# A change to a kernel

A Trainium2 kernel in Tile for eight cores. Each change is traced through the code before it is run; then its result is given, and at the end why.

## The inputs

From the reference program:

~~~python
kernel_name = 'mk_flamingo_gated_d1_seqx_r8_923132'
~~~

The reference program's inputs, by name, type and shape, before any split over the cores:

~~~text
x: bfloat16 [32, 64, 512]
ctx_4096: bfloat16 [32, 64, 512]
mask_1x1xSxS2_ff0: bfloat16 [1, 1, 64, 64]
g_xattn: bfloat16 [1]
g_ffn: bfloat16 [1]
L0_xattn_Wq: bfloat16 [4096, 512]
L0_xattn_Wk: bfloat16 [1024, 512]
L0_xattn_Wv: bfloat16 [1024, 512]
L0_xattn_Wo: bfloat16 [512, 4096]
L0_xattn_q_norm_w: bfloat16 [128]
L0_xattn_k_norm_w: bfloat16 [128]
L0_ffn_gate_w: bfloat16 [16, 512]
L0_ffn_w_gate_up: bfloat16 [16, 256, 512]
L0_ffn_w_down: bfloat16 [16, 512, 128]
L0_ffn_shared_w_gate_up: bfloat16 [1024, 512]
L0_ffn_shared_w_down: bfloat16 [512, 512]
~~~

## The kernel

This version passes the check below.

~~~python
from concourse import mybir
from concourse.masks import make_identity
import concourse.bass as bass
from concourse.libnrt import ArmIdentity
from concourse.kernels.custom_comms.operand import get_peer_info
BF = mybir.dt.bfloat16
F32 = mybir.dt.float32
FH = mybir.dt.float16
ALU = mybir.AluOpType
ACT = mybir.ActivationFunctionType
AX = mybir.AxisListType
PSUM = bass.MemoryType.PSUM
def input_shard_spec():
    C = ("core_a", "core_b", "hbm")
    return {
        "x": (C, None, None),
        "ctx_4096": (C, None, None),
        "L0_xattn_Wq": (C, None),
        "L0_xattn_Wv": (C, None),
        "L0_xattn_Wo": (None, C),
        "L0_ffn_w_gate_up": (C, None, None),
        "L0_ffn_w_down": (C, None, None),
        "L0_ffn_shared_w_gate_up": (C, None),
        "L0_ffn_shared_w_down": (C, None),
    }
def kernel(tc, ins, outs):
    nc = tc.nc
    out = outs[0]
    x, ctx = ins["x"], ins["ctx_4096"]
    Wq, Wk, Wv, Wo = (ins["L0_xattn_" + n] for n in ("Wq", "Wk", "Wv", "Wo"))
    GU, DN = ins["L0_ffn_w_gate_up"], ins["L0_ffn_w_down"]
    SGU, SD, GW = ins["L0_ffn_shared_w_gate_up"], ins["L0_ffn_shared_w_down"], ins["L0_ffn_gate_w"]
    mask = ins["mask_1x1xSxS2_ff0"]
    groups = [list(range(8))]
    NG = 8
    with (
        tc.sbuf_pool(name="per", bufs=1) as per,
        tc.sbuf_pool(name="wk", bufs=2) as wk,
        tc.tile_pool(name="psA", bufs=2, space=PSUM) as psA,
        tc.tile_pool(name="psB", bufs=1, space=PSUM) as psB,
    ):
        early_cm = tc.sbuf_pool(name="early", bufs=1)
        early = early_cm.__enter__()
        ctx_n = early.tile([128, 2, 512], BF, name="ctx_n")
        x_n = per.tile([128, 2, 512], BF, name="x_n")
        wq_n = early.tile([128, 4, 512], BF, name="wq_n")
        wk_n = early.tile([128, 8, 512], BF, name="wk_n")
        wv_n = early.tile([128, 512], BF, name="wv_n")
        wo_n = early.tile([128, 4, 512], BF, name="wo_n")
        gu_n = early.tile([128, 4, 512], BF, name="gu_n")
        dn_n = early.tile([128, 2, 4, 128], BF, name="dn_n")
        sgu_n = early.tile([128, 512], BF, name="sgu_n")
        sd_n = early.tile([64, 512], BF, name="sd_n")
        gw_n = early.tile([16, 512], BF, name="gw_n")
        maskt = per.tile([128, 64], BF, name="maskt")
        nw = per.tile([128, 2], BF, name="nw")
        gts = per.tile([128, 2], BF, name="gts")
        ctx_r = ctx[:, :, :].rearrange("(t b) s d -> (b s) t d", b=2)
        x_r = x[:, :, :].rearrange("(t b) s d -> (b s) t d", b=2)
        wk_r = Wk[:, :].rearrange("(a p) f -> p a f", p=128)
        nc.sync.dma_start(out=wq_n[:], in_=Wq[:, :].rearrange("(a p) f -> p a f", p=128))
        nc.scalar.dma_start(out=ctx_n[:], in_=ctx_r)
        nc.sync.dma_start(out=wk_n[:, 0:4, :], in_=wk_r[:, 0:4, :])
        nc.scalar.dma_start(out=x_n[:], in_=x_r)
        nc.sync.dma_start(out=wk_n[:, 4:8, :], in_=wk_r[:, 4:8, :])
        nc.sync.dma_start(out=wv_n[:], in_=Wv[:, :])
        ET = mybir.EngineType
        order_cm = tc.manual_schedule(engines={ET.PE, ET.Activation, ET.DVE, ET.Pool})
        order_cm.__enter__()
        ident = per.tile([128, 128], BF, name="ident")
        make_identity(nc, ident[:])
        ones1 = per.tile([128, 1], BF, name="ones1")
        nc.vector.memset(ones1[:], 1.0)
        mhalf = per.tile([128, 8], F32, name="mhalf")
        nc.vector.memset(mhalf[:], -0.5)
        identh = per.tile([128, 128], FH, name="identh")
        nc.vector.tensor_copy(out=identh[:], in_=ident[:])
        sel = per.tile([16, 16, 128], FH, name="sel")
        nc.vector.tensor_copy(out=sel[:], in_=ident[0:16, 0:16].unsqueeze(2).broadcast_to([16, 16, 128]))
        iota = per.tile([128, 16], F32, name="iota")
        nc.gpsimd.iota(iota[:], [[1, 16]], base=0, channel_multiplier=0, allow_small_or_imprecise_dtypes=True)
        ptz = [per.tile([128, 2, 4, 128], FH, name=f"ptz{i}") for i in range(2)]
        rot = [0]
        inatt = []
        def big(shape, dt, name):
            if inatt:
                return psB.tile(shape, dt, name=name, tag="op", bufs=2)
            rot[0] = (rot[0] + 1) % 6
            if rot[0] < 2:
                return psA.tile(shape, dt, name=name, tag="big")
            if rot[0] < 4:
                return psB.tile(shape, dt, name=name, tag="op", bufs=2)
            return psB.tile(shape, dt, name=name, tag=("sp", "pt")[rot[0] - 4])
        def evac(out_ap, in_ap, eng):
            if eng == "v":
                return nc.vector.tensor_copy(out=out_ap, in_=in_ap)
            return nc.scalar.copy(out=out_ap, in_=in_ap)
        def tr4(dst, src, eng, dt=BF, rows=128):
            ps = big([128, 4, rows], dt, "ps_tr")
            for kb in range(4):
                nc.tensor.transpose(ps[:, kb, :], src[:, kb * 128:(kb + 1) * 128], (ident if dt == BF else identh)[0:rows, 0:rows])
            return evac(dst, ps[:], eng)
        def tr8(T, col, srcs, eng, dt=BF):
            ps = big([128, 2, 4, 128], dt, "ps_tr")
            for a in range(2):
                for kb in range(4):
                    nc.tensor.transpose(ps[:, a, kb, :], srcs[a][:, kb * 128:(kb + 1) * 128], (ident if dt == BF else identh)[:])
            return evac(T[:, :, col:col + 256].rearrange("p k (a f) -> p a k f", f=128), ps[:], eng)
        wq_t = [early.tile([128, 4, 256], BF, name=f"wq_t{h}") for h in range(2)]
        wo_t = [early.tile([128, 2, 512], BF, name=f"wo_t{h}") for h in range(2)]
        wv_t = early.tile([128, 4, 128], BF, name="wv_t")
        gu_t = per.tile([128, 4, 512], BF, name="gu_t")
        m_t = per.tile([128, 1792], BF, name="m_t")
        wq_all = [per.tile([128, 8, 4, 256], BF, name=f"wq_all{h}") for h in range(2)]
        wo_all = [per.tile([128, 8, 2, 512], BF, name=f"wo_all{h}") for h in range(2)]
        wkT = early.tile([128, 4, 1024], BF, name="wkT")
        wvT = early.tile([128, 8, 4, 128], BF, name="wvT")
        ctxT = early.tile([128, 4, 256], BF, name="ctxT")
        xT = per.tile([128, 4, 256], FH, name="xT")
        gT = per.tile([128, 4, 16], BF, name="gT")
        def gather(cc, dst, src, sem):
            return cc.remote_dma_broadcast_einops(dst, src, remote_sem=sem, repeat="R p f -> S p R f")
        def prep_wq(h):
            for a in range(2):
                g = tr4(wq_t[h][:, :, a * 128:(a + 1) * 128], wq_n[:, 2 * h + a, :], "vs"[a])
            return g
        def prep_wo(h):
            for j in range(2):
                ps = big([128, 4, 128], BF, "ps_wo")
                for a in range(4):
                    nc.tensor.transpose(ps[:, a, :], wo_n[:, a, (2 * h + j) * 128:(2 * h + j + 1) * 128], ident[:])
                evac(wo_t[h][:, j, :], ps[:].rearrange("p a f -> p (a f)"), "vs"[j])
        def after(load, dep):
            tc.add_manual_dep(load.ins, dep.ins.name, mybir.DependencyInfo(mybir.DependencyClass.Sync, mybir.DependencyReason.DATA), reason="dma queue order")
        cc_cm = tc.collective(replica_groups=groups, shared_outs=[wq_all[0][:], wq_all[1][:], wo_all[0][:], wo_all[1][:], wvT[:]], sems=5)
        cc = cc_cm.__enter__()
        def send(i, dst, src):
            inc = gather(cc, dst, src, cc.sems[i])
            cc.wait_inc(cc.sems[i], inc, acquire=[dst])
        def send_wq(h):
            send((0, 2)[h], wq_all[h][:].rearrange("p r k f -> p r (k f)"), wq_t[h][:].rearrange("p k f -> p (k f)"))
        def send_wo(h):
            send(3 + h, wo_all[h][:].rearrange("p r h f -> p r (h f)"), wo_t[h][:].rearrange("p h f -> p (h f)"))
        prep_wq(0)
        send_wq(0)
        gate0 = prep_wq(1)
        d = nc.sync.dma_start(out=wo_n[:], in_=Wo[:, :].rearrange("(a p) f -> p a f", p=128))
        after(d, gate0)
        mask2 = mask[:, :, :, :].rearrange("a b q k -> (a b q) k")
        for h in range(2):
            d = nc.sync.dma_start(out=maskt[h * 64:h * 64 + 64, :], in_=mask2)
            after(d, gate0)
        for i in range(2):
            nc.gpsimd.memset(ptz[i][:], 0.0)
        def ln_stats(src):
            st = wk.tile([128, 6], F32, name="st")
            mv = wk.tile([128, 2], F32, name="mv")
            rs = wk.tile([128, 1], F32, name="rs")
            nc.vector.bn_stats(out=st[:], in_=src)
            nc.vector.bn_aggr(out=mv[:], in_=st[:])
            nc.vector.tensor_scalar(out=rs[:], in0=mv[:, 1:2], scalar1=1e-5, scalar2=None, op0=ALU.add)
            nc.gpsimd.tensor_tensor(out=rs[:], in0=rs[:], in1=mhalf[:, 0:1], op=ALU.pow)
            return mv, rs
        def ln_apply(src, dst, mvrs, lo=None):
            mv, rs = mvrs
            nc.vector.tensor_scalar(out=dst, in0=src, scalar1=mv[:, 0:1], scalar2=rs[:], op0=ALU.subtract, op1=ALU.mult)
            if lo is not None:
                f = wk.tile([128, 512], F32, name="lnf")
                nc.vector.tensor_scalar(out=f[:], in0=src, scalar1=mv[:, 0:1], scalar2=rs[:], op0=ALU.subtract, op1=ALU.mult)
                nc.gpsimd.tensor_tensor(out=lo, in0=f[:], in1=dst, op=ALU.subtract)
        xh = per.tile([128, 2, 512], FH, name="xh")
        wqk = per.tile([128, 1], F32, name="wqk")
        kT = per.tile([128, 8, 256], FH, name="kT")
        v_sb = per.tile([128, 2, 1024], FH, name="v_sb")
        kh = early.tile([128, 2, 1024], FH, name="kh")
        ksq = early.tile([128, 512], F32, name="ksq")
        kss = early.tile([128, 2, 8], F32, name="kss")
        kps = {}
        def k_mm(half, t):
            hs = slice(half * 512, half * 512 + 512)
            kp = psB.tile([128, 512], F32, name="kp", tag=f"acc{t}")
            for kb in range(4):
                nc.tensor.matmul(kp[:], ctxT[:, kb, t * 128:(t + 1) * 128], wkT[:, kb, hs], start=kb == 0, stop=kb == 3)
            kps[half, t] = kp
        def k_sq(half, t):
            kp = kps[half, t]
            for g in range(4):
                nc.scalar.activation(out=ksq[:, g * 128:(g + 1) * 128], in_=kp[:, g * 128:(g + 1) * 128], func=ACT.Square, accum_out=kss[:, t, half * 4 + g:half * 4 + g + 1])
            gs = slice(half * 4, half * 4 + 4)
            nc.vector.tensor_scalar(out=kss[:, t, gs], in0=kss[:, t, gs], scalar1=1.0 / 128, scalar2=1e-5, op0=ALU.mult, op1=ALU.add)
            nc.gpsimd.tensor_tensor(out=kss[:, t, gs], in0=kss[:, t, gs], in1=mhalf[:, 0:4], op=ALU.pow)
        def k_norm(half, t):
            hs = slice(half * 512, half * 512 + 512)
            gs = slice(half * 4, half * 4 + 4)
            return nc.vector.tensor_tensor(
                out=kh[:, t, hs].rearrange("p (g f) -> p g f", f=128),
                in0=kps[half, t][:].rearrange("p (g f) -> p g f", f=128),
                in1=kss[:, t, gs].unsqueeze(2).broadcast_to([128, 4, 128]), op=ALU.mult)
        def k_tr(half, t, name="ps_k"):
            gs = slice(half * 4, half * 4 + 4)
            ps = big([128, 4, 128], FH, name)
            for g in range(4):
                nc.tensor.transpose(ps[:, g, :], kh[:, t, (half * 4 + g) * 128:(half * 4 + g + 1) * 128], identh[:])
            nc.vector.tensor_scalar(out=kT[:, gs, t * 128:(t + 1) * 128], in0=ps[:], scalar1=wqk[:], scalar2=None, op0=ALU.mult)
        tr8(ctxT, 0, [ctx_n[:, 0, :], ctx_n[:, 1, :]], "v")
        tr8(wkT, 0, [wk_n[:, 0, :], wk_n[:, 1, :]], "s")
        tr8(wkT, 256, [wk_n[:, 2, :], wk_n[:, 3, :]], "v")
        mvrs = [ln_stats(x_n[:, t, :]) for t in range(2)]
        k_mm(0, 0)
        k_sq(0, 0)
        k_mm(0, 1)
        for t in range(2):
            ln_apply(x_n[:, t, :], xh[:, t, :], mvrs[t])
        tr8(wkT, 512, [wk_n[:, 4, :], wk_n[:, 5, :]], "v")
        k_sq(0, 1)
        gate1 = k_norm(0, 0)
        tr4(wv_t[:], wv_n[:], "s")
        send(1, wvT[:].rearrange("p r k f -> p r (k f)"), wv_t[:].rearrange("p k f -> p (k f)"))
        send_wq(1)
        with nc.allow_non_contiguous_dma(reason="tiny"):
            for d in (
                nc.sync.dma_start(out=nw[:, 0:1], in_=ins["L0_xattn_q_norm_w"][:].unsqueeze(1)),
                nc.sync.dma_start(out=nw[:, 1:2], in_=ins["L0_xattn_k_norm_w"][:].unsqueeze(1)),
                nc.sync.dma_start(out=gts[:, 0:1], in_=ins["g_xattn"][:].unsqueeze(0).broadcast_to([128, 1])),
                nc.sync.dma_start(out=gts[:, 1:2], in_=ins["g_ffn"][:].unsqueeze(0).broadcast_to([128, 1])),
            ):
                after(d, gate0)
        tr8(xT, 0, [xh[:, 0, :], xh[:, 1, :]], "v", dt=FH)
        tr8(wkT, 768, [wk_n[:, 6, :], wk_n[:, 7, :]], "s")
        k_mm(1, 0)
        gate2 = k_norm(0, 1)
        for d in (
            nc.sync.dma_start(out=gu_n[:], in_=GU[:, :, :].rearrange("e (a p) f -> p (e a) f", p=128)),
            nc.sync.dma_start(out=dn_n[:], in_=DN[:, :, :].rearrange("e (a p) f -> p e a f", p=128)),
            nc.sync.dma_start(out=sgu_n[:], in_=SGU[:, :]),
            nc.sync.dma_start(out=sd_n[:], in_=SD[:, :]),
            nc.sync.dma_start(out=gw_n[:], in_=GW[:, :]),
        ):
            after(d, gate2)
        nc.vector.tensor_tensor(out=wqk[:], in0=nw[:, 0:1], in1=nw[:, 1:2], op=ALU.mult)
        k_tr(0, 0)
        k_tr(0, 1)
        k_sq(1, 0)
        k_mm(1, 1)
        k_sq(1, 1)
        k_norm(1, 0)
        k_norm(1, 1)
        def prep_ffn(part):
            if part == 0:
                for a in range(2):
                    tr8(gu_t, a * 256, [gu_n[:, 2 * a, :], gu_n[:, 2 * a + 1, :]], "vs"[a])
                return
            tr4(m_t[:, 0:512].rearrange("p (k f) -> p k f", k=4), sgu_n[:], "v")
            tr4(m_t[:, 512:768].rearrange("p (k f) -> p k f", k=4), sd_n[:], "s", rows=64)
            ps = big([128, 8, 128], BF, "ps_dn")
            for e in range(2):
                for a in range(4):
                    nc.tensor.transpose(ps[:, e * 4 + a, :], dn_n[:, e, a, :], ident[:])
            evac(m_t[:, 768:1792].rearrange("p (a f) -> p a f", a=8), ps[:], "v")
            tr4(gT[:], gw_n[:], "s", rows=16)
        def v_proj(half):
            for t in range(2):
                hs = slice(half * 512, half * 512 + 512)
                vp = psB.tile([128, 512], F32, name="vp", tag="op", bufs=2)
                for kb in range(4):
                    nc.tensor.matmul(vp[:].rearrange("p (r f) -> p r f", r=4), ctxT[:, kb, t * 128:(t + 1) * 128], wvT[:, half * 4:half * 4 + 4, kb, :], start=kb == 0, stop=kb == 3)
                evac(v_sb[:, t, hs], vp[:], "vs"[t])
        oT = per.tile([128, 32, 256], FH, name="oT")
        acc = [psB.tile([128, 512], F32, name=f"at{t}", tag=f"acc{t}") for t in range(2)]
        st_ = [dict() for _ in range(NG)]
        def hi(i):
            return i // 4, 2 * (i % 4)
        def q_mm(i, hp):
            half, s0 = hi(i)
            qp = psA.tile([128, 2, 256], F32, name="qp", tag="big")
            for j in range(2):
                for kb in range(4):
                    nc.tensor.matmul(qp[:, j, :], wq_all[half][:, s0 + hp, kb, j * 128:(j + 1) * 128], xT[:, kb, :], start=kb == 0, stop=kb == 3)
            st_[i]["qp", hp] = qp
        def q_ev(i, hp):
            d = st_[i]
            if hp == 0:
                d["q"] = wk.tile([128, 4, 4, 64], FH, name="q_sb")
                d["q2"] = wk.tile([128, 4, 4, 64], BF, name="q2")
            qv = d["qp", hp][:].rearrange("p j (b s) -> p j b s", s=64)
            qo = d["q"][:, :, hp * 2:hp * 2 + 2, :].rearrange("p b j s -> p j b s")
            (nc.vector.tensor_copy if hp else nc.scalar.copy)(out=qo, in_=qv)
        def q_sq(i, hp):
            d = st_[i]
            nc.scalar.activation(out=d["q2"][:, :, hp * 2:hp * 2 + 2, :], in_=d["q"][:, :, hp * 2:hp * 2 + 2, :], func=ACT.Square)
        def s_mm(i):
            d = st_[i]
            _, s0 = hi(i)
            d["ssq"] = ssq = psB.tile([128, 8], F32, name="ssq", tag="pt")
            d["sp"] = sp = psB.tile([128, 8, 64], F32, name="sp", tag="sp")
            for hp in range(2):
                for b in range(4):
                    n = hp * 4 + b
                    nc.tensor.matmul(ssq[:, n:n + 1], d["q2"][:, b, hp * 2:hp * 2 + 2, :].rearrange("p j s -> p (j s)"), ones1[:], start=True, stop=True)
            for hp in range(2):
                for b in range(4):
                    n = hp * 4 + b
                    nc.tensor.matmul(sp[:, n, :], d["q"][:, b, hp * 2:hp * 2 + 2, :].rearrange("p j s -> p (j s)"), kT[:, s0 + hp, b * 64:(b + 1) * 64], start=True, stop=True)
        def c_rq(i):
            d = st_[i]
            d["rq"] = rq = wk.tile([128, 8], F32, name="rq")
            nc.vector.tensor_scalar(out=rq[:], in0=d["ssq"][:], scalar1=128e-5, scalar2=None, op0=ALU.add)
            nc.gpsimd.tensor_tensor(out=rq[:], in0=rq[:], in1=mhalf[:], op=ALU.pow)
        def c_t1(i):
            d = st_[i]
            d["t1"] = t1 = wk.tile([128, 8, 64], F32, name="t1")
            nc.vector.tensor_tensor(out=t1[:], in0=d["sp"][:], in1=d["rq"][:].unsqueeze(2).broadcast_to([128, 8, 64]), op=ALU.mult)
            nc.gpsimd.tensor_tensor(out=t1[:], in0=t1[:], in1=maskt[:].unsqueeze(1).broadcast_to([128, 8, 64]), op=ALU.add)
        def c_max(i):
            d = st_[i]
            d["nm"] = nm = wk.tile([128, 8], F32, name="nm")
            nc.vector.tensor_reduce(out=nm[:], in_=d["t1"][:], axis=AX.X, op=ALU.max)
        def c_sub(i):
            d = st_[i]
            t1 = d["t1"]
            nc.gpsimd.tensor_tensor(out=t1[:], in0=t1[:], in1=d["nm"][:].unsqueeze(2).broadcast_to([128, 8, 64]), op=ALU.subtract)
        def c_exp(i):
            d = st_[i]
            d["ex"] = ex = wk.tile([128, 8, 64], FH, name="ex")
            nc.scalar.activation(out=ex[:], in_=d["t1"][:], func=ACT.Exp)
        def c_pr(i):
            d = st_[i]
            ex = d["ex"]
            sm = wk.tile([128, 8], F32, name="sm")
            nc.vector.tensor_reduce(out=sm[:], in_=ex[:], axis=AX.X, op=ALU.add)
            nc.vector.reciprocal(out=sm[:], in_=sm[:])
            d["sm"] = sm
        def c_pr2(i):
            d = st_[i]
            ex, sm = d["ex"], d["sm"]
            d["pr"] = pr = wk.tile([128, 2, 4, 64], FH, name="pr")
            nc.vector.tensor_tensor(out=pr[:].rearrange("p h b k -> p (h b) k"), in0=ex[:], in1=sm[:].unsqueeze(2).broadcast_to([128, 8, 64]), op=ALU.mult)
        def pt_mm(i):
            d = st_[i]
            pt = psB.tile([128, 2, 2, 128], FH, name="pt", tag="pt")
            for t in range(2):
                for hp in range(2):
                    nc.tensor.transpose(pt[:, t, hp, :], d["pr"][:, hp, 2 * t:2 * t + 2, :].rearrange("p b k -> p (b k)"), identh[:])
            z = ptz[i % 2]
            for half in range(2):
                pp = slice(half * 64, half * 64 + 64)
                nc.scalar.copy(
                    out=z[pp, :, :, pp],
                    in_=pt[pp].rearrange("p t hp (j s) -> p t (hp j) s", s=64))
        def pv_mm(i):
            _, s0 = hi(i)
            z = ptz[i % 2]
            for t in range(2):
                op_ = psB.tile([128, 4, 128], F32, name="op_", tag="op", bufs=2)
                for hp in range(2):
                    nc.tensor.matmul(op_[:, 2 * hp:2 * hp + 2, :], v_sb[:, t, (s0 + hp) * 128:(s0 + hp + 1) * 128], z[:, t, 2 * hp:2 * hp + 2, :], start=True, stop=True)
                st_[i]["op", t] = op_
        def o_ev(i):
            for t in range(2):
                nc.scalar.copy(out=oT[:, i * 4:i * 4 + 4, t * 128:(t + 1) * 128], in_=st_[i]["op", t][:])
        def o_mm(t, i):
            half, s0 = hi(i)
            for j in range(4):
                hd = i * 4 + j
                nc.tensor.matmul(acc[t][:], oT[:, hd, t * 128:(t + 1) * 128], wo_all[half][:, s0 + j // 2, j % 2, :], start=hd == 0, stop=hd == 31)
        late_ = {}
        def open_ffn():
            cc_cm.__exit__(None, None, None)
            early_cm.__exit__(None, None, None)
            late_["cm"] = tc.tile_pool(name="late", bufs=1, reuse_waits="tile")
            late_["p"] = late_["cm"].__enter__()
            late_["gu"] = gu_all = late_["p"].tile([128, 8, 4, 512], BF, name="gu_all")
            late_["m"] = m_all = late_["p"].tile([128, 8, 1792], BF, name="m_all")
            with tc.collective(replica_groups=groups, shared_outs=[gu_all[:], m_all[:]], sems=2, stream="ffn") as c2:
                inc2 = gather(c2, gu_all[:].rearrange("p r k f -> p r (k f)"), gu_t[:].rearrange("p k f -> p (k f)"), c2.sems[0])
                inc3 = gather(c2, m_all[:], m_t[:], c2.sems[1])
                c2.wait_inc(c2.sems[0], inc2, acquire=[gu_all[:]])
                c2.wait_inc(c2.sems[1], inc3, acquire=[m_all[:]])
        fill = {4: [(0, 0)], 5: [(0, 1)], 6: [(0, 2)], 7: [(0, 3)], 8: [(1, 0), (1, 1), (0, 4), (1, 2)], 9: [(1, 3), (0, 5)], 10: [(1, 4), (0, 6)], 11: [(0, 7), (1, 5), (1, 6), (1, 7)]}
        inatt.append(1)
        tg = per.tile([128, 2], F32, name="tg")
        for i in range(NG + 4):
            j1, j2, j3, j4 = i - 1, i - 2, i - 3, i - 4
            has = lambda j: 0 <= j < NG
            if has(j2):
                c_max(j2)
            if has(i):
                q_mm(i, 0)
                q_ev(i, 0)
                q_sq(i, 0)
            if has(j4):
                pv_mm(j4)
            if has(j3):
                c_pr(j3)
            if i == 1:
                k_tr(1, 0)
                k_tr(1, 1)
            if has(j1):
                s_mm(j1)
                c_rq(j1)
            if has(j2):
                c_sub(j2)
            if has(j3):
                c_pr2(j3)
            if has(i):
                q_mm(i, 1)
                q_ev(i, 1)
            if has(j1):
                c_t1(j1)
            if has(j4):
                o_ev(j4)
            if has(j3):
                pt_mm(j3)
            if has(i):
                q_sq(i, 1)
            if has(j2):
                c_exp(j2)
            if i == 1:
                prep_wo(0)
                prep_wo(1)
                send_wo(0)
                send_wo(1)
            if i == 1:
                v_proj(0)
            if i == 2:
                v_proj(1)
                prep_ffn(0)
                prep_ffn(1)
            if i == 3:
                nc.scalar.activation(out=tg[:], in_=gts[:], func=ACT.Tanh)
                open_ffn()
            for c in fill.get(i, ()):
                o_mm(*c)
        order_cm.__exit__(None, None, None)
        late, late_cm, gu_all, m_all = late_["p"], late_["cm"], late_["gu"], late_["m"]
        at = acc
        inatt.clear()
        x1 = late.tile([128, 2, 512], F32, name="x1")
        x2h = late.tile([128, 2, 512], FH, name="x2h")
        x2T = late.tile([128, 4, 256], FH, name="x2T")
        x2l = late.tile([128, 2, 512], FH, name="x2l")
        x2lT = late.tile([128, 4, 256], FH, name="x2lT")
        cT = late.tile([16, 256], FH, name="cT")
        for t in range(2):
            nc.vector.scalar_tensor_tensor(out=x1[:, t, :], in0=at[t][:], scalar=tg[:, 0:1], in1=x_n[:, t, :], op0=ALU.mult, op1=ALU.add)
            ln_apply(x1[:, t, :], x2h[:, t, :], ln_stats(x1[:, t, :]), x2l[:, t, :])
            ps = big([128, 4, 128], FH, "ps_x2")
            for kb in range(4):
                nc.tensor.transpose(ps[:, kb, :], x2h[:, t, kb * 128:(kb + 1) * 128], identh[:])
            evac(x2T[:, :, t * 128:(t + 1) * 128], ps[:], "s")
        for t in range(2):
            ps = big([128, 4, 128], FH, "ps_x2")
            for kb in range(4):
                nc.tensor.transpose(ps[:, kb, :], x2l[:, t, kb * 128:(kb + 1) * 128], identh[:])
            evac(x2lT[:, :, t * 128:(t + 1) * 128], ps[:], "v")
            lp = psB.tile([128, 16], F32, name="lp", tag="pt")
            for part in range(2):
                for kb in range(4):
                    nc.tensor.matmul(lp[:], (x2T, x2lT)[part][:, kb, t * 128:(t + 1) * 128], gT[:, kb, :], start=part + kb == 0, stop=part + kb == 4)
            lg = wk.tile([128, 16], F32, name="lg")
            nc.vector.tensor_copy(out=lg[:], in_=lp[:])
            mx = wk.tile([128, 8], F32, name="mx")
            ix = wk.tile([128, 8], mybir.dt.uint32, name="ix")
            ixf = wk.tile([128, 2], F32, name="ixf")
            nc.vector.max(out=mx[:], in_=lg[:])
            nc.vector.max_index(out=ix[:], in_max=mx[:], in_values=lg[:])
            nc.vector.tensor_copy(out=ixf[:], in_=ix[:, 0:2])
            dd = wk.tile([128, 1], F32, name="dd")
            nc.vector.tensor_tensor(out=dd[:], in0=mx[:, 0:1], in1=mx[:, 1:2], op=ALU.subtract)
            nc.scalar.activation(out=dd[:], in_=dd[:], func=ACT.Tanh, scale=0.5)
            w12 = wk.tile([128, 2], F32, name="w12")
            nc.vector.tensor_scalar(out=w12[:, 0:1], in0=dd[:], scalar1=0.5, scalar2=0.5, op0=ALU.mult, op1=ALU.add)
            nc.vector.tensor_scalar(out=w12[:, 1:2], in0=dd[:], scalar1=-0.5, scalar2=0.5, op0=ALU.mult, op1=ALU.add)
            c1 = wk.tile([128, 16], F32, name="c1")
            c2 = wk.tile([128, 16], F32, name="c2")
            cb = wk.tile([128, 16], FH, name="cb")
            nc.vector.tensor_scalar(out=c1[:], in0=iota[:], scalar1=ixf[:, 0:1], scalar2=w12[:, 0:1], op0=ALU.is_equal, op1=ALU.mult)
            nc.vector.tensor_scalar(out=c2[:], in0=iota[:], scalar1=ixf[:, 1:2], scalar2=w12[:, 1:2], op0=ALU.is_equal, op1=ALU.mult)
            nc.vector.tensor_tensor(out=cb[:], in0=c1[:], in1=c2[:], op=ALU.add)
            cp = psB.tile([16, 128], FH, name="cp", tag="pt")
            nc.tensor.transpose(cp[:], cb[:], identh[:])
            nc.vector.tensor_copy(out=cT[:, t * 128:(t + 1) * 128], in_=cp[:])
        yp = [psB.tile([128, 512], F32, name="yp0", tag="acc0")]
        wq_flat = [w[:].rearrange("p r k f -> p (r k f)") for w in wq_all]
        acts = wq_flat[1][:, 0:5120].rearrange("p (i t) -> p i t", t=256)
        for i in range(20):
            gp = big([128, 2, 256], F32, "gp")
            for j in range(2):
                for kb in range(4):
                    if i < 4:
                        w = m_all[:, j * 4 + i, kb * 128:(kb + 1) * 128]
                    else:
                        r, el = (i - 4) // 2, (i - 4) % 2
                        o = el * 256 + j * 128
                        w = gu_all[:, r, kb, o:o + 128]
                    nc.tensor.matmul(gp[:, j, :], w, x2T[:, kb, :], start=kb == 0, stop=kb == 3)
            sg = wk.tile([128, 256], BF, name="sg")
            nc.scalar.activation(out=sg[:], in_=gp[:, 0, :], func=ACT.Silu)
            if i < 4:
                nc.vector.tensor_tensor(out=acts[:, i, :], in0=gp[:, 1, :], in1=sg[:], op=ALU.mult)
            else:
                e = i - 4
                if e % 2 == 0:
                    cbp = big([128, 2, 256], F32, "cbp")
                    for ee in range(2):
                        nc.tensor.matmul(cbp[:, ee, :], sel[:, e + ee, :], cT[:], start=True, stop=True)
                tm = wk.tile([128, 256], BF, name="tm")
                nc.vector.tensor_tensor(out=tm[:], in0=gp[:, 1, :], in1=sg[:], op=ALU.mult)
                nc.vector.tensor_tensor(out=acts[:, i, :], in0=cbp[:, e % 2, :], in1=tm[:], op=ALU.mult)
        y_bf = wq_flat[1][:, 5120:6144].rearrange("p (t f) -> p t f", t=2)
        y_all = [wq_flat[0][:, 0:4096].rearrange("p (r f) -> p r f", r=8)] + [wq_flat[0][:, 4096 + h * 2048:6144 + h * 2048].rearrange("p (r f) -> p r f", r=8) for h in range(2)]
        out_r = out[:, :, :].rearrange("(r t b) s d -> t (b s) r d", t=2, b=2)
        def down(ps, t, c0, cn):
            for i in range(20):
                if i < 4:
                    r0, rn = c0 // 64, cn // 64
                    w = m_all[:, r0:r0 + rn, 512 + i * 64:512 + (i + 1) * 64]
                    o = ps.rearrange("p (r f) -> p r f", r=rn)
                else:
                    r, el = (i - 4) // 2, (i - 4) % 2
                    w = m_all[:, r, 768 + el * 512 + c0:768 + el * 512 + c0 + cn]
                    o = ps
                nc.tensor.matmul(o, acts[:, i, t * 128:(t + 1) * 128], w, start=i == 0, stop=i == 19)
        at_logical = {a.logical: a.pa for a in (ArmIdentity(k, n=128) for k in range(128))}
        def ship(cc, n, t, c0, cn):
            src = y_bf[:, t, c0:c0 + cn]
            for arm in tc.SwitchCoreId([ET.Pool], n=128):
                rank = arm.logical % 8
                base = arm.logical - rank
                root = at_logical[base]
                if rank:
                    peer = get_peer_info(arm.pa, root)
                    cc.remote_dma(y_all[n][:, rank, :], src, remote_sem=cc.sems[n], pid=root.pnc, routing_id=root.rid, dma_engine_mask=peer.peer_dma_mask)
                else:
                    if n == 0:
                        cc.wait_entry_barrier(synchronizes=[y_all[n]])
                    total = sum(get_peer_info(at_logical[base + r], root).peer_dma_mask.bit_count() for r in range(1, 8))
                    cc.wait_inc(cc.sems[n], total, acquire=[y_all[n]])
            nc.scalar.dma_start(out=out_r[t][:, 0, c0:c0 + cn], in_=src)
            nc.sync.dma_start(out=out_r[t][:, 1:8, c0:c0 + cn], in_=y_all[n][:, 1:8, :])
        with tc.collective(replica_groups=groups, shared_outs=y_all, sems=3, stream="out") as cc:
            down(yp[0][:], 0, 0, 512)
            nc.vector.scalar_tensor_tensor(out=y_bf[:, 0, :], in0=yp[0][:], scalar=tg[:, 1:2], in1=x1[:, 0, :], op0=ALU.mult, op1=ALU.add)
            ship(cc, 0, 0, 0, 512)
            for h in range(2):
                yh = psB.tile([128, 256], F32, name="yh", tag=("acc1", "acc0")[h])
                down(yh[:], 1, h * 256, 256)
                nc.vector.scalar_tensor_tensor(out=y_bf[:, 1, h * 256:h * 256 + 256], in0=yh[:], scalar=tg[:, 1:2], in1=x1[:, 1, h * 256:h * 256 + 256], op0=ALU.mult, op1=ALU.add)
                ship(cc, 1 + h, 1, h * 256, 256)
        late_cm.__exit__(None, None, None)
~~~

## The check

Each version is built for the chip and then run in the instruction-level simulator with its race detector on. The run must end, and the outputs must be finite and agree with the reference within bounds. A version can fail by a data race, a semaphore race, a deadlock, NaN or inf, wrong values, a read of memory that it has not written, or a refusal by the build. The simulator fills memory that was never written with NaN and refuses most reads of bytes that still belong to an earlier tile. Tile gives a tile its slot at its first write; tiles of one tag take their slots in the order in which the code first writes them, while other ready work may be reordered; a deadlock over slots is found when the kernel is built. The race detector takes semaphore waits and drains, with what follows from them, as order. Queue order serves between TensorE's matmuls and transposes, except in the row-tile case below; on another engine it does not order a compute instruction's write after an earlier compute instruction's read, whatever the distance. It also counts as data races, when nothing orders them, two engines on one PSUM bank and 32-partition quadrant, reads included; two matmuls from different row tiles of one tiling mode into one bank and quadrant; and two Pool instructions in which different Q7 cores both read or both write the same 16 partitions, the cores being counted from each operand's start partition. A wait on an engine's compute instruction covers its earlier compute instructions. Most reads of SBUF or PSUM bytes last written under another tensor's name are refused, padding included.

## Change 1, to the kernel above

~~~diff
--- before.py
+++ after.py
@@ -227,7 +227,6 @@
                 after(d, gate0)
         tr8(xT, 0, [xh[:, 0, :], xh[:, 1, :]], "v", dt=FH)
         tr8(wkT, 768, [wk_n[:, 6, :], wk_n[:, 7, :]], "s")
-        k_mm(1, 0)
         gate2 = k_norm(0, 1)
         for d in (
             nc.sync.dma_start(out=gu_n[:], in_=GU[:, :, :].rearrange("e (a p) f -> p (e a) f", p=128)),
@@ -240,11 +239,6 @@
         nc.vector.tensor_tensor(out=wqk[:], in0=nw[:, 0:1], in1=nw[:, 1:2], op=ALU.mult)
         k_tr(0, 0)
         k_tr(0, 1)
-        k_sq(1, 0)
-        k_mm(1, 1)
-        k_sq(1, 1)
-        k_norm(1, 0)
-        k_norm(1, 1)
         def prep_ffn(part):
             if part == 0:
                 for a in range(2):
@@ -376,45 +370,56 @@
                 inc3 = gather(c2, m_all[:], m_t[:], c2.sems[1])
                 c2.wait_inc(c2.sems[0], inc2, acquire=[gu_all[:]])
                 c2.wait_inc(c2.sems[1], inc3, acquire=[m_all[:]])
-        fill = {4: [(0, 0)], 5: [(0, 1)], 6: [(0, 2)], 7: [(0, 3)], 8: [(1, 0), (1, 1), (0, 4), (1, 2)], 9: [(1, 3), (0, 5)], 10: [(1, 4), (0, 6)], 11: [(0, 7), (1, 5), (1, 6), (1, 7)]}
+        fill_a = {8: [(0, 4), (1, 2)], 9: [(1, 4), (0, 5)], 10: []}
+        fill_b = {4: [(0, 0)], 5: [(0, 1)], 6: [(0, 2)], 7: [(0, 3)], 8: [(1, 3)], 9: [(0, 6)], 10: [(0, 7), (1, 5), (1, 6), (1, 7)]}
         inatt.append(1)
         tg = per.tile([128, 2], F32, name="tg")
-        for i in range(NG + 4):
-            j1, j2, j3, j4 = i - 1, i - 2, i - 3, i - 4
+        for i in range(NG + 3):
+            j1, j2, j3 = i - 1, i - 2, i - 3
             has = lambda j: 0 <= j < NG
-            if has(j2):
-                c_max(j2)
+            if has(j3):
+                c_pr(j3)
+                c_pr2(j3)
             if has(i):
                 q_mm(i, 0)
                 q_ev(i, 0)
                 q_sq(i, 0)
-            if has(j4):
-                pv_mm(j4)
-            if has(j3):
-                c_pr(j3)
+            if i == 0:
+                k_mm(1, 0)
+                k_sq(1, 0)
             if i == 1:
                 k_tr(1, 0)
                 k_tr(1, 1)
             if has(j1):
-                s_mm(j1)
+                if i < NG:
+                    s_mm(j1)
                 c_rq(j1)
             if has(j2):
+                c_max(j2)
                 c_sub(j2)
             if has(j3):
-                c_pr2(j3)
+                pt_mm(j3)
+            if has(j2):
+                c_exp(j2)
             if has(i):
                 q_mm(i, 1)
                 q_ev(i, 1)
             if has(j1):
                 c_t1(j1)
-            if has(j4):
-                o_ev(j4)
+            if i == 0:
+                k_norm(1, 0)
+                k_mm(1, 1)
+                k_sq(1, 1)
+            for c in fill_a.get(i, ()):
+                o_mm(*c)
             if has(j3):
-                pt_mm(j3)
+                pv_mm(j3)
             if has(i):
                 q_sq(i, 1)
-            if has(j2):
-                c_exp(j2)
+            if has(j3):
+                o_ev(j3)
+            if i == 0:
+                k_norm(1, 1)
             if i == 1:
                 prep_wo(0)
                 prep_wo(1)
@@ -429,31 +434,35 @@
             if i == 3:
                 nc.scalar.activation(out=tg[:], in_=gts[:], func=ACT.Tanh)
                 open_ffn()
-            for c in fill.get(i, ()):
+            for c in fill_b.get(i, ()):
                 o_mm(*c)
-        order_cm.__exit__(None, None, None)
+            if i == NG - 1:
+                s_mm(i)
+                o_mm(1, 0)
+                o_mm(1, 1)
         late, late_cm, gu_all, m_all = late_["p"], late_["cm"], late_["gu"], late_["m"]
         at = acc
         inatt.clear()
         x1 = late.tile([128, 2, 512], F32, name="x1")
-        x2h = late.tile([128, 2, 512], FH, name="x2h")
-        x2T = late.tile([128, 4, 256], FH, name="x2T")
+        x2h = xh
+        x2T = xT
         x2l = late.tile([128, 2, 512], FH, name="x2l")
         x2lT = late.tile([128, 4, 256], FH, name="x2lT")
         cT = late.tile([16, 256], FH, name="cT")
-        for t in range(2):
+        silu_warm = wk.tile([128, 1], F32, name="silu_warm")
+        nc.scalar.activation(out=silu_warm[:], in_=mhalf[:, 0:1], func=ACT.Silu)
+        def ln2_a(t):
             nc.vector.scalar_tensor_tensor(out=x1[:, t, :], in0=at[t][:], scalar=tg[:, 0:1], in1=x_n[:, t, :], op0=ALU.mult, op1=ALU.add)
-            ln_apply(x1[:, t, :], x2h[:, t, :], ln_stats(x1[:, t, :]), x2l[:, t, :])
-            ps = big([128, 4, 128], FH, "ps_x2")
-            for kb in range(4):
-                nc.tensor.transpose(ps[:, kb, :], x2h[:, t, kb * 128:(kb + 1) * 128], identh[:])
-            evac(x2T[:, :, t * 128:(t + 1) * 128], ps[:], "s")
-        for t in range(2):
-            ps = big([128, 4, 128], FH, "ps_x2")
-            for kb in range(4):
-                nc.tensor.transpose(ps[:, kb, :], x2l[:, t, kb * 128:(kb + 1) * 128], identh[:])
-            evac(x2lT[:, :, t * 128:(t + 1) * 128], ps[:], "v")
-            lp = psB.tile([128, 16], F32, name="lp", tag="pt")
+            return ln_stats(x1[:, t, :])
+        def x2_tr(t, src, dst):
+            for h in range(2):
+                ps = big([128, 2, 128], FH, "ps_x2")
+                for k in range(2):
+                    kb = 2 * h + k
+                    nc.tensor.transpose(ps[:, k, :], src[:, t, kb * 128:(kb + 1) * 128], identh[:])
+                evac(dst[:, 2 * h:2 * h + 2, t * 128:(t + 1) * 128], ps[:], "vs"[h])
+        def router_a(t):
+            lp = psB.tile([128, 16], F32, name="lp", tag=f"acc{t}")
             for part in range(2):
                 for kb in range(4):
                     nc.tensor.matmul(lp[:], (x2T, x2lT)[part][:, kb, t * 128:(t + 1) * 128], gT[:, kb, :], start=part + kb == 0, stop=part + kb == 4)
@@ -463,11 +472,11 @@
             ix = wk.tile([128, 8], mybir.dt.uint32, name="ix")
             ixf = wk.tile([128, 2], F32, name="ixf")
             nc.vector.max(out=mx[:], in_=lg[:])
-            nc.vector.max_index(out=ix[:], in_max=mx[:], in_values=lg[:])
-            nc.vector.tensor_copy(out=ixf[:], in_=ix[:, 0:2])
             dd = wk.tile([128, 1], F32, name="dd")
             nc.vector.tensor_tensor(out=dd[:], in0=mx[:, 0:1], in1=mx[:, 1:2], op=ALU.subtract)
             nc.scalar.activation(out=dd[:], in_=dd[:], func=ACT.Tanh, scale=0.5)
+            nc.vector.max_index(out=ix[:], in_max=mx[:], in_values=lg[:])
+            nc.vector.tensor_copy(out=ixf[:], in_=ix[:, 0:2])
             w12 = wk.tile([128, 2], F32, name="w12")
             nc.vector.tensor_scalar(out=w12[:, 0:1], in0=dd[:], scalar1=0.5, scalar2=0.5, op0=ALU.mult, op1=ALU.add)
             nc.vector.tensor_scalar(out=w12[:, 1:2], in0=dd[:], scalar1=-0.5, scalar2=0.5, op0=ALU.mult, op1=ALU.add)
@@ -477,14 +486,18 @@
             nc.vector.tensor_scalar(out=c1[:], in0=iota[:], scalar1=ixf[:, 0:1], scalar2=w12[:, 0:1], op0=ALU.is_equal, op1=ALU.mult)
             nc.vector.tensor_scalar(out=c2[:], in0=iota[:], scalar1=ixf[:, 1:2], scalar2=w12[:, 1:2], op0=ALU.is_equal, op1=ALU.mult)
             nc.vector.tensor_tensor(out=cb[:], in0=c1[:], in1=c2[:], op=ALU.add)
-            cp = psB.tile([16, 128], FH, name="cp", tag="pt")
+            return cb
+        def router_b(t, cb):
+            cp = psB.tile([16, 128], FH, name="cp", tag=f"acc{t}")
             nc.tensor.transpose(cp[:], cb[:], identh[:])
             nc.vector.tensor_copy(out=cT[:, t * 128:(t + 1) * 128], in_=cp[:])
-        yp = [psB.tile([128, 512], F32, name="yp0", tag="acc0")]
         wq_flat = [w[:].rearrange("p r k f -> p (r k f)") for w in wq_all]
         acts = wq_flat[1][:, 0:5120].rearrange("p (i t) -> p i t", t=256)
-        for i in range(20):
-            gp = big([128, 2, 256], F32, "gp")
+        tms, cbps = {}, {}
+        def up(i, t=None):
+            ts = slice(0, 256) if t is None else slice(t * 128, t * 128 + 128)
+            n = ts.stop - ts.start
+            gp = big([128, 2, n], F32, "gp")
             for j in range(2):
                 for kb in range(4):
                     if i < 4:
@@ -493,20 +506,48 @@
                         r, el = (i - 4) // 2, (i - 4) % 2
                         o = el * 256 + j * 128
                         w = gu_all[:, r, kb, o:o + 128]
-                    nc.tensor.matmul(gp[:, j, :], w, x2T[:, kb, :], start=kb == 0, stop=kb == 3)
-            sg = wk.tile([128, 256], BF, name="sg")
-            nc.scalar.activation(out=sg[:], in_=gp[:, 0, :], func=ACT.Silu)
-            if i < 4:
-                nc.vector.tensor_tensor(out=acts[:, i, :], in0=gp[:, 1, :], in1=sg[:], op=ALU.mult)
-            else:
-                e = i - 4
-                if e % 2 == 0:
-                    cbp = big([128, 2, 256], F32, "cbp")
-                    for ee in range(2):
-                        nc.tensor.matmul(cbp[:, ee, :], sel[:, e + ee, :], cT[:], start=True, stop=True)
-                tm = wk.tile([128, 256], BF, name="tm")
-                nc.vector.tensor_tensor(out=tm[:], in0=gp[:, 1, :], in1=sg[:], op=ALU.mult)
-                nc.vector.tensor_tensor(out=acts[:, i, :], in0=cbp[:, e % 2, :], in1=tm[:], op=ALU.mult)
+                    nc.tensor.matmul(gp[:, j, :], w, x2T[:, kb, ts], start=kb == 0, stop=kb == 3)
+            sg = wk.tile([128, 256], BF, name="sg", bufs=3)
+            if i not in tms:
+                tms[i] = acts[:, i, :] if i < 4 else wk.tile([128, 256], BF, name="tm", bufs=4)
+            nc.scalar.activation(out=sg[:, ts], in_=gp[:, 0, :], func=ACT.Silu)
+            nc.vector.tensor_tensor(out=tms[i][:, ts], in0=gp[:, 1, :], in1=sg[:, ts], op=ALU.mult)
+        def combine(i):
+            e = i - 4
+            if e % 2 == 0:
+                cbps[0] = big([128, 2, 256], F32, "cbp")
+                for ee in range(2):
+                    nc.tensor.matmul(cbps[0][:, ee, :], sel[:, e + ee, :], cT[:], start=True, stop=True)
+            nc.vector.tensor_tensor(out=acts[:, i, :], in0=cbps[0][:, e % 2, :], in1=tms[i][:], op=ALU.mult)
+        mr = ln2_a(0)
+        ln_apply(x1[:, 0, :], x2h[:, 0, :], mr, x2l[:, 0, :])
+        x2_tr(0, x2h, x2T)
+        mr = ln2_a(1)
+        for i in range(4):
+            up(i, 0)
+        x2_tr(0, x2l, x2lT)
+        ln_apply(x1[:, 1, :], x2h[:, 1, :], mr, x2l[:, 1, :])
+        cb0 = router_a(0)
+        up(4, 0)
+        x2_tr(1, x2h, x2T)
+        up(5, 0)
+        for i in range(4):
+            up(i, 1)
+        router_b(0, cb0)
+        x2_tr(1, x2l, x2lT)
+        cb1 = router_a(1)
+        up(4, 1)
+        up(5, 1)
+        up(6)
+        router_b(1, cb1)
+        combine(4)
+        combine(5)
+        up(7)
+        for i in range(6, 20):
+            combine(i)
+            if i + 2 < 20:
+                up(i + 2)
+        order_cm.__exit__(None, None, None)
         y_bf = wq_flat[1][:, 5120:6144].rearrange("p (t f) -> p t f", t=2)
         y_all = [wq_flat[0][:, 0:4096].rearrange("p (r f) -> p r f", r=8)] + [wq_flat[0][:, 4096 + h * 2048:6144 + h * 2048].rearrange("p (r f) -> p r f", r=8) for h in range(2)]
         out_r = out[:, :, :].rearrange("(r t b) s d -> t (b s) r d", t=2, b=2)
@@ -539,6 +580,7 @@
             nc.scalar.dma_start(out=out_r[t][:, 0, c0:c0 + cn], in_=src)
             nc.sync.dma_start(out=out_r[t][:, 1:8, c0:c0 + cn], in_=y_all[n][:, 1:8, :])
         with tc.collective(replica_groups=groups, shared_outs=y_all, sems=3, stream="out") as cc:
+            yp = [psB.tile([128, 512], F32, name="yp0", tag="acc0")]
             down(yp[0][:], 0, 0, 512)
             nc.vector.scalar_tensor_tensor(out=y_bf[:, 0, :], in0=yp[0][:], scalar=tg[:, 1:2], in1=x1[:, 0, :], op0=ALU.mult, op1=ALU.add)
             ship(cc, 0, 0, 0, 512)
~~~

### Trace

1. The hunks in order.
- `k_mm(1, 0)`, `k_sq(1, 0)`, `k_mm(1, 1)`, `k_sq(1, 1)` and both `k_norm(1, *)` leave the preamble (tags acc0, acc1; `kss`, `ksq`, `kh`).
- `fill` becomes `fill_a` and `fill_b`. The loop shrinks to NG+3 = 11 trips, with pv and o_ev moved one trip earlier, the k work placed at i == 0, and `s_mm(7)` at the end of trip 7.
- `order_cm.__exit__` moves past the expert loop, so the four engines keep written order there.
- `x2h = xh` and `x2T = xT`; `silu_warm` is new.
- LN2, router and up are split by token half. `lp` and `cp` go from tag pt to acc{t}.
- `sg` gets bufs=3 and `tm` bufs=4. `yp0` is created later.

2. K move: are the bytes ready, and is any reader too early? `k_mm(1,0)` takes acc0, whose holder kp(0,0) was last read by `gate1 = k_norm(0, 0)`. `k_mm(1,1)` takes acc1, whose holder kp(0,1) ended at `gate2`. wkT columns 512–1023 come from `tr8(wkT, 512…)` and `tr8(wkT, 768…)`, both before the loop. At i == 0 the order is k_mm(1,0), k_sq(1,0), k_norm(1,0), k_mm(1,1), k_sq(1,1), k_norm(1,1). Each norm follows its own square and pow. The readers `k_tr(1, 0)` and `k_tr(1, 1)` sit at i == 1. The first `s_mm` that touches kT heads 4–7 is s_mm(2) at trip 3. `kh`, `ksq` and `kss` live in early, closed at i == 3 by `open_ffn`; their last use is trip 1.

3. Is acc free for the o_mm tiles? `at0` is first written at trip 4 by o_mm(0,0), and `at1` at the end of trip 7. The kp tiles were released at trip 0. The tile() call for `acc` stands before k_mm(1,0) in the code, but a slot is given at first write, so kp(1,*) comes first.

4. Loop by hand.
- Trip 0: q_mm(0,0), k work, q_mm(0,1), q_sq(0,1).
- Trip 3: c_pr(0), c_pr2(0), q_mm(3,0), s_mm(2), c_rq(2), c_max(1), c_sub(1), pt_mm(0), c_exp(1), q_mm(3,1), c_t1(2), pv_mm(0), q_sq(3,1), o_ev(0).
- ex(0) was made by c_exp(0) at trip 2, and t1(1) by c_t1(1) at trip 2. v_sb was finished by `v_proj(1)` at trip 2. All producers are earlier.

5. Can tag pt (one slot) lock? In trip 3 the order is ssq(2) written, c_rq(2) reads it, then pt(0) is written and the ACT copies read it. In trip 4 ssq(3) follows. In trip 7, after pt(4) is copied, s_mm(7) writes ssq(7). In trip 8 `if i < NG` skips s_mm and c_rq(7) reads it ahead of pt_mm(5). The holder's last reader always precedes the next writer in written order.

6. Tag sp: sp(6) is read by c_t1(6) in trip 7, sp(7) is written at its end, and c_t1(7) reads it in trip 8. s_mm(7) needs q2 of head pair 1; `q_sq(i, 1)` of trip 7 stands above `if i == NG - 1`. Tag op: the two op_ tiles of pv_mm(j3) are read by o_ev(j3) before any other op user.

7. The wk rings of two. q(i) replaces q(i−2), read by s_mm(i−2) in trip i−1. t1(j1) replaces t1(i−3), whose c_exp ran in trip i−1. ex(j) is written in trip j+2 and last read in c_pr2 of trip j+3; ex(j+2) comes in trip j+4. ptz[j%2] is read by pv_mm(j) in the trip that fills it, two trips before its next fill.

8. Does every o_mm occur once and in order? For t=0: 0,1,2,3 in trips 4–7, 4 in 8 (a), 5 in 9 (a), 6 in 9 (b), 7 in 10. For t=1: 0 and 1 after trip 7, 2 and 3 in trip 8, 4 in 9, 5–7 in 10. `start=hd == 0` and `stop=hd == 31` land first and last. Sources: o_ev(j) runs in trip j+3. (0,4) in 8a needs trip 7; (1,4) and (0,5) in 9a need trips 7 and 8; (0,6) in 9b needs o_ev of trip 9, which is above `fill_b`; (0,7) in 10b likewise. The count is sixteen, each supplied.

9. Reused names: xh was last read by `tr8(xT…)`, and xT by q_mm(7,1) in trip 7. The rewrites through ln_apply and x2_tr are to the same tensors, so no foreign bytes appear, and the tracker sees the PE reads. Shapes [128,2,512] and [128,4,256], both FH, match the removed late tiles. acts lies over wq_all[1], last read in trip 7.

10. Tail, acc tags. acc0 order: at0 (read by ln2_a(0)), lp0 (copied to lg), cp0 (copied to cT), yp0, yh1. acc1: at1, read by ln2_a(1), which stands before router_a(1); then lp1, cp1, yh0. No slot is requested while a later instruction must still read it. router_a(0) reads x2lT[:, :, 0:128], written by `x2_tr(0, x2l, x2lT)`; router_a(1) reads half 1, written just above it.

11. up and combine. up(0..3, 0) follows x2_tr(0,x2h); up(*,1) and up(6) follow x2_tr(1,x2h). combine(4) reads both halves of tms[4], from up(4,0) and up(4,1), and all of cT, after `router_b(1, cb1)`. The loop gives combine 6–19 and up 8–19; with 4, 5, 6, 7 before it, all twenty rows of acts are written.

12. Does cbp or tm overrun? cbp(4) is read by combine(4) and combine(5) with no big between. cbp(6) is followed by up(8), then combine(7). big returns to a slot only after six calls, so the holder is long read. tm: 4, 5, 6 are live, then 7 after combine(5); up(8) takes slot 4, free after combine(4). The DVE write after a DVE read in that slot needs a wait that Tile derives from the release of the tile. cb0 waits in a ring of two while router_a(1) writes cb1 only after router_b(0).

13. Engine rules: `in0=cbps[0][…]` in PSUM with tms in SBUF is one PSUM input. Act reads gp[:,0] and DVE then reads gp[:,1] behind sg, so the two readers of one bank, which the Trainium skill's PSUM page calls a collision if simultaneous, are ordered by `in1=sg[:, ts]`. The PE's writes of half j=1 against the Act read share one tensor's bank and are serialised. j=1's start clears bits only, after j=0's group is complete.

14. Space in bytes per partition. late loses 2048 + 2048. wk gains 512 (sg), 1024 (tm) and about 64 (silu_warm), so the net is about −2.5 KB against a passing layout; early's peak, about 62.5 KB, stays under late's 70,144. Sum: per ≈113,100, wk ≈25,500, late 70,144, near 208,750 of about 212,800.

15. Does written order over the tail make a cycle? Every dependency and slot release found in steps 5–12 points backwards in written order, so that order itself is a valid run. ACT's silu_warm reads only mhalf, set at the start. Collective calls keep their order; `out` still opens after all of it.

16. Weighing: no fault was met. The riskiest new access is s_mm(7) taking pt and sp a trip early; it is closed by `if i < NG:` with c_rq(7) ahead of pt_mm(5). What remains is unseen builder behaviour under a longer manual schedule. The forecast is that the version passes.

Verdict before the run: it passes the check (chance of passing: 86 in 100).

### Result

The version passed the check.

## Why change 1 passed

A near version deadlocked:

~~~text
concourse.bass_interp.DeadlockException: Deadlock detected!
Tile sg_1271 (needed by I-1273, InstActivation from kernel.py::514) is waiting for a slot of tag 'sg' (without tag= or offset=, a tile's tag is its name) of pool 'wk' (bufs=4); all of that tag's slots are held by sg_1182, sg_1194, sg_1206, sg_1218.
If the tiles on a line above must be live at the same time, raise bufs= for their tag or give some of them another tag.
Core 0, ins I-1274, InstTensorTensor from kernel.py::515 deadlocked waiting for instruction I-1273, InstActivation from kernel.py::514 to complete in instruction I-1274
[cut]
~~~

From that version to this one:

~~~diff
--- before.py
+++ after.py
@@ -494,5 +494,5 @@
         wq_flat = [w[:].rearrange("p r k f -> p (r k f)") for w in wq_all]
         acts = wq_flat[1][:, 0:5120].rearrange("p (i t) -> p i t", t=256)
-        sgs, tms, cbps = {}, {}, {}
+        tms, cbps = {}, {}
         def up(i, t=None):
             ts = slice(0, 256) if t is None else slice(t * 128, t * 128 + 128)
@@ -508,8 +508,7 @@
                         w = gu_all[:, r, kb, o:o + 128]
                     nc.tensor.matmul(gp[:, j, :], w, x2T[:, kb, ts], start=kb == 0, stop=kb == 3)
-            if i not in sgs:
-                sgs[i] = wk.tile([128, 256], BF, name="sg", bufs=4)
+            sg = wk.tile([128, 256], BF, name="sg", bufs=3)
+            if i not in tms:
                 tms[i] = acts[:, i, :] if i < 4 else wk.tile([128, 256], BF, name="tm", bufs=4)
-            sg = sgs[i]
             nc.scalar.activation(out=sg[:, ts], in_=gp[:, 0, :], func=ACT.Silu)
             nc.vector.tensor_tensor(out=tms[i][:, ts], in0=gp[:, 1, :], in1=sg[:, ts], op=ALU.mult)
~~~

The place where this change could most easily have broken is the `sg` ring in `up`, now called once per token half for i = 0 to 5. `up(0, 0)` to `up(3, 0)` run first, then `up(4, 0)` and `up(5, 0)`, and only then `up(i, 1)` for i = 0 to 3.

The line that keeps this right is `sg = wk.tile([128, 256], BF, name="sg", bufs=3)`, executed on every call. Each `sg` is written by that call's Silu and last read by that call's `tensor_tensor`. A slot is therefore freed by work already written above the next request.

The near version kept `sgs[i]` for both halves with bufs=4. After four half-0 calls, four tiles were held, each still needed by its `up(i, 1)`. `up(4, 0)` asked for a fifth. The message says so: `sg_1271` waits while `sg_1182`, `sg_1194`, `sg_1206` and `sg_1218` hold all slots (those of i = 0 to 3, the first four that the code writes). Until `order_cm.__exit__`, the engines keep written order, so the releasing halves stood behind the stuck Silu.

`tms[i]` does span both halves, but `combine(4)` and `combine(5)` precede `up(7)`, and rows 0 to 3 live in `acts`. At most three `tm` tiles are therefore live before `up(7)`, with four slots.

The deciding rule comes from the message and the check: a tile waits while every slot of its tag is held by a tile that is still needed.

On a chip. No chip run of this version is shown, and a pass in the simulator leaves that open.

The trace in hindsight. The forecast was right, but the ring that broke the near version was never traced. `sg` appears only in steps 1, 13 and 14, as a listing, a read order and a byte count. Step 15 draws its no-cycle conclusion from releases "found in steps 5–12", which do not include `sg`. That conclusion holds, because each `sg` dies inside its own call, but it was incomplete as argued.

Step 12 comes nearest: its `tm` count (4, 5, 6 live, then 7 after `combine(5)`) and its six-call rotation of `big` recount correctly. Steps 8 and 14 also recount: sixteen `o_mm` calls, and late at 70,144 bytes.

One line of step 4 is out of order: in trip 0 only `k_mm(1, 0)` and `k_sq(1, 0)` stand before `q_mm(0, 1)`; `k_norm(1, 0)`, `k_mm(1, 1)` and `k_sq(1, 1)` follow it, and `k_norm(1, 1)` follows `q_sq(0, 1)`. Step 2 has the order of the k work right, and no conclusion rests on the slip. The result settles the doubt of step 16 about a longer manual schedule, for this version only.

To carry over. When a loop body is split into halves under a fixed engine order, count for each tag how many tiles stay live between a first half and its second half, and compare that with bufs. Do it for every tile the body allocates, the short-lived ones included.
